# A change to a kernel

A Trainium2 kernel in Tile. Each change is traced through the code before it is run; then its result is given, and at the end why.

## The inputs

From the reference program:

~~~python
kernel_name = 'mk_prb_d1_jaxref_r4_3da668'
~~~

The reference program's inputs, by name, type and shape:

~~~text
L0_attn_x: float32 [4, 1024, 256]
L0_attn_gamma: float32 [256]
L0_attn_W_qkv: float32 [256, 3072]
L0_attn_W_gates: float32 [256, 16]
L0_attn_b_gates: float32 [16]
L0_attn_W_out: float32 [1024, 256]
L0_ffn_wqkv: float32 [2, 256, 1536]
L0_ffn_q_scale: float32 [2, 64]
L0_ffn_k_scale: float32 [2, 64]
L0_ffn_wo: float32 [2, 512, 256]
L0_ffn_ln_g: float32 [2, 256]
L0_ffn_ln_b: float32 [2, 256]
L0_ffn_w1: float32 [2, 256, 1364]
L0_ffn_b1: float32 [2, 1364]
L0_ffn_w2: float32 [2, 682, 256]
L0_ffn_b2: float32 [2, 256]
~~~

## The kernel

This version passes the check below. Parts that the changes do not touch are left out, as marked.

~~~python
from contextlib import ExitStack
import concourse.bass as bass
import concourse.tile as tile
from concourse import mybir
from concourse._compat import with_exitstack
F32 = mybir.dt.float32
AF = mybir.ActivationFunctionType
ALU = mybir.AluOpType
AX = mybir.AxisListType
PSUM = bass.MemoryType.PSUM
P = 128
BATCH = 4
SEQ = 1024
DIM = 256
NC = DIM // P
TB = 256
NT = TB // P
NBLK = SEQ // TB
D = 64
HA = 16
PA = HA // 2
INA = HA * D
WA = 64
GA = 4
DEPTH = 2
HB = 8
PB = HB // 2
INB = HB * D
HID = 682
NM = -(-HID // P)
TAIL = HID - (NM - 1) * P
EPS = 1e-5
BIG = 3.0e38
UNIT = NC * (TB + 1) + 2
N_UNIT = 92
N_GE = 4
N_SMALL = 40
LAG = 2
class Buf:
    __slots__ = ("kind", "left", "end", "slot", "t", "writers", "readers", "base")
    def __init__(self, kind, t=None):
        self.kind, self.t, self.slot = kind, t, None
        self.left, self.end = 0, 0.0
        self.writers, self.readers, self.base = [], [], []
class Op:
    __slots__ = (
        "us", "fn", "bufs", "fresh", "mode", "rank", "lat", "left", "ready", "users", "done",
        "start", "end", "eng", "name", "n",
    )
class Plan:
    LAT = {"PE": 0.25, "DVE": 0.3, "ACT": 0.3, "POOL": 0.3, "SP": 2.0}
    SLACK = {"DVE": 1.2, "POOL": 1.2}
    SWITCH = {"PE": 0.1, "ACT": 1.4}
    TURN = {"PE": 10.0, "ACT": 40.0}
    IDLE = 300.0
    LOOK = 200.0
    def __init__(self, slots, spare):
        self.free = {k: [[0.0, t] for t in ts] for k, ts in slots.items()}
        self.spare = spare
        self.ops = []
        self.rank = 0.0
    def buf(self, kind):
        return Buf(kind)
    def op(self, us, fn, r=(), w=(), a=(), mode=None, lat=None, name=""):
        o = Op()
        o.us, o.fn, o.mode, o.lat, o.name = us, fn, mode, lat, name
        o.rank, o.n = self.rank, len(self.ops)
        if "PE" in us:
            self.rank += us["PE"]
        o.users, o.done, o.ready = [], False, 0.0
        deps = set()
        for b in r:
            deps.update(b.writers)
            b.readers.append(o)
        for b in w:
            deps.update(b.writers, b.readers)
            b.writers, b.readers, b.base = [o], [], [o]
        for b in a:
            deps.update(b.readers, b.base)
            b.writers = b.writers + [o]
        deps.discard(o)
        o.bufs = list({id(b): b for b in (*r, *w, *a)}.values())
        for b in o.bufs:
            b.left += 1
        for d in deps:
            d.users.append(o)
        o.left = len(deps)
        self.ops.append(o)
        return o
    def run(self):
        engines = ("PE", "ACT", "DVE", "POOL", "SP")
        at = dict.fromkeys(engines, 0.0)
        mode = dict.fromkeys(engines)
        waiting = {e: [] for e in engines}
        def enter(o):
            for e in o.us:
                waiting[e].append(o)
        for o in self.ops:
            if not o.left:
# ... lines 100 to 168 left out
    def emit(self):
        for o in self.order:
            o.fn(o.eng)
# ... lines 172 to 197 left out
):
# ... lines 199 to 201 left out
    const = ctx.enter_context(tc.tile_pool(name="const", bufs=1))
    work = ctx.enter_context(tc.tile_pool(name="work", bufs=1))
    psum = ctx.enter_context(tc.tile_pool(name="psum", bufs=1, space=PSUM))
    dram = ctx.enter_context(tc.tile_pool(name="dram", bufs=1, space=bass.MemoryType.DRAM))
    plan = Plan(
        {
            "w": [work.tile([P, UNIT], F32, name=f"w{n}") for n in range(N_UNIT)],
            "g": [work.tile([P, TB], F32, name=f"g{n}") for n in range(N_GE)],
            "s": [work.tile([P, 32], F32, name=f"s{n}") for n in range(N_SMALL)],
            "ps": [psum.tile([P, 512], F32, name=f"ps{n}") for n in range(8)],
# ... lines 212 to 214 left out
    op, buf = plan.op, plan.buf
    def fixed(shape, name):
        return Buf(None, const.tile(shape, F32, name=name))
    def load(dst, src, b, us=2.3, eng="SP"):
        op({eng: 0.3}, lambda e: queue(e).dma_start(dst, src), a=(b,), lat=us, name="load")
    def queue(e):
        return {"SP": nc.sync, "ACT": nc.scalar, "POOL": nc.gpsimd}[e]
    blocks = [(b, g) for b in range(BATCH) for g in range(NBLK)]
    xs = {}
    def load_x(n):
        b, g = blocks[n]
        xs[n] = xb = buf("w")
        op(
            {"SP": 1.1},
            lambda e: nc.sync.dma_start(
                v2(xb, NT, DIM), x[b, g * TB : (g + 1) * TB].rearrange("(i p) f -> p i f", p=P)
            ),
            w=(xb,), name="x",
        )
    def v2(b, m, n):
        return b.t[:, : m * n].rearrange("p (m n) -> p m n", m=m)
    def v3(b, k, m, n):
        return b.t[:, : k * m * n].rearrange("p (k m n) -> p k m n", k=k, m=m)
    load_x(0)
    ident = fixed([P, P], "ident")
    load(ident.t, ident_d, ident, eng="ACT")
    gam = fixed([P, NC], "gam")
    load(gam.t, gamma.rearrange("(c p) -> p c", p=P), gam, eng="ACT")
    def unit(pieces, us=2.3):
        u = buf("w")
        for n, (to, m, of) in enumerate(pieces):
            def bring(e, to=to, m=m, of=of):
                nc.sync.dma_start(u.t[:, to : to + m], of)
            op({"SP": m / 465}, bring, a=(u,), lat=us, name="weights")
        return u
    def attention_weights(n):
        return [
            [
                unit([(0, 512, w_qkv[c * P : (c + 1) * P, at : at + 512])])
                for c in range(NC)
            ]
            for at in (n * INA, n * INA + 512)
        ]
    b_wv, b_wq, b_wk = (attention_weights(n) for n in (2, 0, 1))
    wg = fixed([P, NC, HA], "wg")
    load(wg.t, w_gates.rearrange("(c p) n -> p c n", p=P), wg, eng="ACT")
    bg = fixed([P, HA], "bg")
    load(bg.t, b_gates.partition_broadcast(P), bg, eng="ACT")
    mask_a = fixed([P, 2, P], "mask_a")
    load(mask_a.t, mask_a_d, mask_a, eng="ACT")
    mhalf = fixed([P, 2 * HB], "mhalf")
    op({"POOL": 0.1}, lambda e: nc.gpsimd.memset(mhalf.t, -0.5), w=(mhalf,))
    load_x(1)
    b_wout = [
        unit(
            [(j * DIM, DIM, w_out[(2 * k + j) * P : (2 * k + j + 1) * P, :]) for j in range(2)],
        )
        for k in range(PA // 2)
    ]
    b2r = [fixed([P, DIM], f"b2r{l}") for l in range(DEPTH)]
    for l in range(DEPTH):
        load(b2r[l].t, b2[l].partition_broadcast(P), b2r[l])
    mask_b = fixed([P, 2 * P], "mask_b")
    load(mask_b.t, mask_b_d, mask_b)
    carried = [
        [Buf(None, dram.tile([P, NT * DIM], F32, name=f"c{k}_{n}")) for n in range(len(blocks))]
        for k in range(DEPTH + 1)
    ]
    def store(dst, src, n):
        op(
            {"SP": 1.1}, lambda e: nc.sync.dma_start(dst.t, src.t[:, : NT * DIM]),
            r=(src,), w=(dst,), name="store",
        )
    def fetch(src, b):
        op(
            {"SP": 1.1}, lambda e: nc.sync.dma_start(b.t[:, : NT * DIM], src.t),
            r=(src,), w=(b,), name="fetch",
        )
    def rsqrt(dst, src):
        nc.gpsimd.tensor_tensor(dst, src, mhalf.t[:, : src.shape[1]], ALU.pow)
    COPY = {256: (0.27, 0.342), 512: (0.485, 0.608)}
    def move(dst, src, n, r, w=(), a=(), name="move"):
        def fn(e):
            if e == "ACT":
                nc.scalar.copy(dst(), src())
            else:
                nc.vector.tensor_copy(dst(), src())
        act, dve = COPY[n]
        op({"ACT": act, "DVE": dve}, fn, r=r, w=w, a=a, name=name)
    def whole(b):
        return lambda: b.t[:, :512]
    def transposes(pairs, bank, r, name):
        def fn(e):
            for o, i in pairs():
                nc.tensor.transpose(o, i, ident.t)
        op({"PE": 0.437}, fn, r=(*r, ident), w=(bank,), mode="full", name=name)
    lw = {}
    def load_layer(l):
        full = (NM - 1) * P
        w = lw[l] = {}
        rows = lambda c: slice(c * P, (c + 1) * P)
        w["wqkv"] = [
            [unit([(0, 512, wqkv[l, rows(c), m * INB : (m + 1) * INB])]) for c in range(NC)]
            for m in range(3)
        ]
        w["wo"] = [
            unit([(j * DIM, DIM, wo[l, rows(2 * k + j), :]) for j in range(2)])
            for k in range(PB // 2)
        ]
        w["w1"] = {}
# ... lines 325 to 340 left out
        for k, (n, c) in enumerate((n, c) for n in range(2) for c in range(NC)):
            def last(e, n=n, c=c):
                at = c * P + n * P // 2
                nc.sync.dma_start(
                    e1.t[:, at : at + TAIL], w1[l, rows(c), n * HID + full : (n + 1) * HID]
                )
# ... lines 347 to 362 left out
        w["b1"] = bb = const.tile([P, 2, NM], F32, name=f"b1{l}")
        w["v"] = v = const.tile([P, 2, NC], F32, name=f"v{l}")
        b_vec = w["b_vec"] = Buf(None, 1)
        def put(dst, src):
            op({"SP": 0.45}, lambda e: nc.sync.dma_start(dst, src), a=(b_vec,), name="vectors")
# ... lines 368 to 377 left out
    scs = [const.tile([P, 2, D], F32, name=f"sc{k}") for k in range(2)]
# ... lines 379 to 404 left out
                def fold(e, u=u, k=k):
                    f = scs[k].rearrange("p n d -> p (n d)")
                    nc.gpsimd.tensor_tensor(
                        v2(u, 4, 2 * D), v2(u, 4, 2 * D),
                        f.unsqueeze(1).to_broadcast([P, 4, 2 * D]), ALU.mult,
                    )
                op({"POOL": 1.25}, fold, r=(b_scs[k],), w=(u,), name="fold")
    def first_attention(n, before):
# ... lines 413 to 417 left out
        X = lambda: v2(xb, NT, DIM)
        def stats(e):
            for i in range(NT):
                nc.vector.bn_stats(st.t[:, i * 6 : i * 6 + 6], X()[:, i, :])
                nc.vector.bn_aggr(st.t[:, 12 + 2 * i : 14 + 2 * i], st.t[:, i * 6 : i * 6 + 6])
            nc.vector.tensor_scalar_add(st.t[:, 16:18], var(), EPS)
            nc.vector.reciprocal(st.t[:, 18:20], st.t[:, 16:18])
            nc.vector.scalar_tensor_tensor(
                st.t[:, 18:20], var(), float(DIM), st.t[:, 18:20], ALU.mult, ALU.mult
            )
            nc.vector.tensor_scalar_max(st.t[:, 18:20], st.t[:, 18:20], 1e-24)
        def var():
            return st.t[:, 12:16].rearrange("p (i s) -> p i s", i=NT)[:, :, 1]
# ... lines 431 to 440 left out
        )
        def normal(e, to, at):
            for i in range(NT):
                {"DVE": nc.vector, "POOL": nc.gpsimd}[e].tensor_scalar(
                    v2(to, NT, DIM)[:, i, :], X()[:, i, :], st.t[:, 12 + 2 * i : 13 + 2 * i],
                    st.t[:, at + i : at + i + 1], ALU.subtract, ALU.mult,
                )
# ... lines 448 to 461 left out
        def scaled(e):
            for c in range(NC):
                at = slice(c * TB, (c + 1) * TB)
                if e == "ACT":
                    nc.scalar.mul(hT.t[:, at], pt.t[:, at], gam.t[:, c : c + 1])
                else:
                    nc.vector.tensor_scalar_mul(hT.t[:, at], pt.t[:, at], gam.t[:, c : c + 1])
        op({"ACT": 0.9, "DVE": 0.95}, scaled, r=(pt, gam), w=(hT,), name="hT")
        H = lambda c, i: hT.t[:, c * TB + i * P : c * TB + (i + 1) * P]
        pg, gate = buf("ps"), buf("s")
        def gates(e):
            for i in range(NT):
                for c in range(NC):
                    nc.tensor.matmul(
                        pg.t[:, i * HA : (i + 1) * HA], H(c, i), wg.t[:, c, :],
                        start=(c == 0), stop=(c == NC - 1),
                    )
        op({"PE": 0.91}, gates, r=(hT, wg), w=(pg,), mode="full", name="gates")
        def gate_in(e):
            nc.vector.tensor_tensor(
                gate.t.rearrange("p (i h) -> p i h", i=NT),
                pg.t[:, : NT * HA].rearrange("p (i h) -> p i h", i=NT),
                bg.t.unsqueeze(1).to_broadcast([P, NT, HA]), ALU.add,
            )
            nc.vector.tensor_scalar_max(gate.t, gate.t, -87.0)
# ... lines 487 to 491 left out
        def gate_out(e):
            nc.vector.tensor_scalar_add(gate.t, gate.t, 1.0)
            nc.vector.reciprocal(gate.t, gate.t)
# ... lines 495 to 500 left out
                def values(e, pv=pv, h=h, i=i):
                    for c in range(NC):
                        nc.tensor.matmul(
                            pv.t, H(c, i), b_wv[h][c].t[:, :512],
                            start=(c == 0), stop=(c == NC - 1),
                        )
# ... lines 507 to 544 left out
        for q4 in range(PA // GA):
            qd, kd = [], []
            for d in range(GA // 2):
                duo = q4 * (GA // 2) + d
                for wn, to in ((0, qd), (1, kd)):
                    pq, u = buf("ps"), buf("w")
                    W = (b_wq, b_wk)[wn][q4]
                    def project(e, pq=pq, duo=duo, W=W):
                        for j in range(2):
                            p = 2 * duo + j
                            for c in range(NC):
                                nc.tensor.matmul(
                                    pq.t[:, j * TB : (j + 1) * TB],
                                    W[c].t[:, p % GA * P : (p % GA + 1) * P],
                                    hT.t[:, c * TB : (c + 1) * TB],
                                    start=(c == 0), stop=(c == NC - 1),
                                )
# ... lines 562 to 570 left out
                            def ends(e, u=u, at=at, f=f, to_f=to_f, d=d):
                                nc.gpsimd.tensor_copy(
                                    v2(f, GA, P)[:, 2 * d : 2 * d + 2, to_f : to_f + WA],
                                    v2(u, 2, TB)[:, :, at : at + WA],
                                )
                            op({"POOL": 0.27}, ends, r=(u,), a=(f,), name="ends")
                    to.append(u)
            for i in range(NT):
                pss = [buf("ps") for _ in range(2)]
                def scores(e, pss=pss, i=i, qd=qd, kd=kd, f=fk[q4]):
                    for u in range(GA):
                        for blk in range(2):
                            at = i * P + blk * WA
                            for j in range(2):
                                r = slice(j * D, (j + 1) * D)
                                nc.tensor.matmul(
                                    pss[j].t[blk * WA : (blk + 1) * WA, u * P : (u + 1) * P],
                                    v2(qd[u // 2], 2, TB)[r, u % 2, at : at + WA],
                                    v2(kd[u // 2], 2, TB)[r, u % 2, at - WA : at + WA]
                                    if at else v2(f, GA, P)[r, u, :],
                                    start=True, stop=True,
                                )
                op({"PE": 0.88}, scores, r=(*qd, *kd, *(() if i else (fk[q4],))), w=pss, mode="rc", name="sa")
                sTs = []
                for j in range(2):
                    s, sm, pp, sT = buf("w"), buf("s"), buf("ps"), buf("w")
                    mk = mask_a.t[:, int(g == 0 and i == 0)]
                    def least(e, s=s, sm=sm, ps=pss[j], mk=mk):
                        for u in range(GA):
                            at = slice(u * P, (u + 1) * P)
                            nc.vector.tensor_tensor_reduce(
                                s.t[:, at], ps.t[:, at], mk, -1.0 / D**0.5, BIG,
                                ALU.add, ALU.min, sm.t[:, u : u + 1],
                            )
                    op({"DVE": 0.85}, least, r=(pss[j], mask_a), w=(s, sm), name="min")
                    def expo(e, s=s, sm=sm):
                        for u in range(GA):
                            at = slice(u * P, (u + 1) * P)
                            nc.scalar.activation(
                                s.t[:, at], s.t[:, at], AF.Exp, bias=sm.t[:, u : u + 1],
                                scale=-1.0, accum_out=sm.t[:, GA + u : GA + u + 1],
                            )
# ... lines 613 to 619 left out
                    )
                    def weigh(e, s=s, sm=sm, q4=q4, i=i, j=j):
                        for u in range(GA):
                            at = slice(u * P, (u + 1) * P)
                            h = i * HA + 2 * (q4 * GA + u) + j
                            nc.gpsimd.tensor_scalar(
                                s.t[:, at], s.t[:, at], sm.t[:, 2 * GA + u : 2 * GA + u + 1],
                                gate.t[:, h : h + 1], ALU.mult, ALU.mult,
                            )
# ... lines 629 to 638 left out
                po, oT = buf("ps"), buf("w")
                def attend(e, po=po, sTs=sTs, q4=q4, i=i):
                    for u in range(GA):
                        for blk, v in enumerate((vss[i][q4], vts[i][q4])):
                            for j in range(2):
                                h = 2 * u + j
                                at = slice(u * P + blk * WA, u * P + (blk + 1) * WA)
                                nc.tensor.matmul(
                                    po.t[j * D : (j + 1) * D, at],
                                    v.t[:, h * D : (h + 1) * D], sTs[j].t[:, at],
                                    start=True, stop=True,
                                )
# ... lines 651 to 666 left out
            def project_out(e, pr=pr, i=i):
                for p in range(PA):
                    u = p % GA
                    nc.tensor.matmul(
                        pr.t[:, :DIM], oTs[i][p // GA].t[:, u * P : (u + 1) * P],
                        v2(b_wout[p // 2], 2, DIM)[:, p % 2, :], start=(p == 0), stop=(p == PA - 1),
                    )
            op({"PE": 3.5}, project_out, r=(*oTs[i], *b_wout), w=(pr,), mode="full", name="pr")
            def add(e, pr=pr, i=i):
                nc.vector.tensor_tensor(X()[:, i, :], pr.t[:, :DIM], X()[:, i, :], ALU.add)
            op({"DVE": 0.345}, add, r=(pr,), w=(xb,), name="acc")
        store(carried[DEPTH][n], xb, n)
    def layer(l, n, before):
# ... lines 680 to 693 left out
        move(
            lambda: v2(y, NC, TB + 1)[:, :, 1:], lambda: v2(pt, NC, TB), 512, r=(pt,), a=(y,),
            name="lift",
        )
        first = TB + 1
        if g:
            y_old = before["y"]
            op(
                {"POOL": 0.18},
                lambda e: nc.gpsimd.tensor_copy(
                    y.t[:, first : first + 1], y_old.t[:, first + TB : first + TB + 1]
                ),
                r=(y_old,), a=(y,),
            )
        else:
            op(
                {"POOL": 0.1},
                lambda e: nc.gpsimd.memset(y.t[:, first : first + 1], 0.0), a=(y,),
            )
        before["y"] = y
        y2 = buf("w")
        for i in range(NT):
            kT_old, vt_old = before.get("kv", (None, None))
            ti = g * NT + i
            cos, sin = turn[0, ti // 4], turn[1, ti // 4]
            ps = [buf("ps") for _ in range(3)]
            for m in range(3):
                def project(e, m=m, p=ps[m], i=i):
                    for c in range(NC):
                        at = 1 + c * TB + i * P
                        nc.tensor.matmul(
                            p.t, y.t[:, at : at + P], w["wqkv"][m][c].t[:, :512],
                            start=(c == 0), stop=(c == NC - 1),
                        )
                op({"PE": 1.72}, project, r=(y, *w["wqkv"][m]), w=(ps[m],), mode="full", name="qkvb")
            vt = buf("w")
            raw = [buf("w") for _ in range(2)]
            for m in range(2):
                move(whole(raw[m]), whole(ps[m]), 512, r=(ps[m],), w=(raw[m],))
            move(whole(vt), whole(ps[2]), 512, r=(ps[2],), w=(vt,))
            nrm, rn = buf("s"), buf("s")
            for m in range(2):
                sq = buf("w")
                op(
                    {"ACT": 0.536},
                    lambda e, sq=sq, m=m, raw=raw: nc.scalar.activation(
                        sq.t[:, :512], raw[m].t[:, :512], AF.Square
# ... lines 741 to 743 left out
                op(
                    {"DVE": 0.595},
                    lambda e, sq=sq, m=m, nrm=nrm: nc.vector.tensor_reduce(
                        nrm.t[:, m * HB : (m + 1) * HB], v2(sq, HB, D), AX.X, ALU.add
                    ),
                    r=(sq,), a=(nrm,), name="ss",
                )
            op(
                {"DVE": 0.18},
                lambda e, nrm=nrm: nc.vector.tensor_scalar_max(
                    nrm.t[:, : 2 * HB], nrm.t[:, : 2 * HB], 1e-24
# ... lines 755 to 757 left out
            op(
                {"POOL": 3.2},
                lambda e, nrm=nrm, rn=rn: rsqrt(rn.t[:, : 2 * HB], nrm.t[:, : 2 * HB]),
                r=(mhalf, nrm), w=(rn,), name="rn",
            )
            op(
                {"DVE": 0.18},
                lambda e, rn=rn: nc.vector.tensor_scalar_mul(rn.t[:, :HB], rn.t[:, :HB], -1.0),
                w=(rn,),
            )
            turned = []
            for m in range(2):
                rot, rc, pT, T = buf("w"), buf("w"), buf("ps"), buf("w")
                def swap(e, rot=rot, m=m, raw=raw, ti=ti, sin=sin):
                    for u in range(2):
                        to, of = slice(u * 32, u * 32 + 32), slice(32 - u * 32, 64 - u * 32)
                        nc.gpsimd.tensor_tensor(
                            v2(rot, HB, D)[:, :, to], v2(raw[m], HB, D)[:, :, of],
                            v3(sin, 4, 2, D)[:, ti % 4, m, to].unsqueeze(1).to_broadcast([P, HB, D // 2]),
                            ALU.mult,
                        )
                op({"POOL": 1.38}, swap, r=(raw[m], sin), w=(rot,), name="rot")
                op(
                    {"DVE": 0.61},
                    lambda e, rc=rc, m=m, raw=raw, ti=ti, cos=cos: nc.vector.tensor_tensor(
                        v2(rc, HB, D), v2(raw[m], HB, D),
                        v3(cos, 4, 2, D)[:, ti % 4, m].unsqueeze(1).to_broadcast([P, HB, D]), ALU.mult,
                    ),
                    r=(raw[m], cos), w=(rc,), name="cos",
                )
                op(
                    {"DVE": 0.61},
                    lambda e, rc=rc, rot=rot: nc.vector.tensor_tensor(
                        rc.t[:, :512], rc.t[:, :512], rot.t[:, :512], ALU.add
                    ),
                    r=(rot,), w=(rc,), name="add",
                )
                if m:
                    op(
                        {"DVE": 0.61},
                        lambda e, rc=rc, rn=rn: nc.vector.tensor_tensor(
                            v2(rc, HB, D), v2(rc, HB, D),
                            rn.t[:, HB : 2 * HB].unsqueeze(2).to_broadcast([P, HB, D]), ALU.mult,
                        ),
                        r=(rn,), w=(rc,), name="kn",
                    )
                transposes(
                    lambda pT=pT, rc=rc: [
                        (pT.t[:, p * P : (p + 1) * P], rc.t[:, p * P : (p + 1) * P])
                        for p in range(PB)
                    ],
                    pT, (rc,), "qkT",
                )
                move(whole(T), whole(pT), 512, r=(pT,), w=(T,))
                turned.append(T)
            qT, kT = turned
            f = 0 if kT_old is not None else 1
            span = slice(f * P, 2 * P)
            po, oT = buf("ps"), buf("w")
            pss = [[buf("ps") for _ in range(2)] for _ in range(2)]
            def scores(e, pss=pss, qT=qT, kTs=(kT_old, kT), f=f):
                for hf in range(2):
                    for u in range(2):
                        p = slice((2 * hf + u) * P, (2 * hf + u + 1) * P)
                        for k in range(f, 2):
                            for j in range(2):
                                r = slice(j * D, (j + 1) * D)
                                nc.tensor.matmul(
                                    pss[hf][j].t[:, u * 2 * P + k * P : u * 2 * P + (k + 1) * P],
                                    qT.t[r, p], kTs[k].t[r, p], start=True, stop=True,
                                )
            op(
                {"PE": 1.9 / (1 + f)}, scores,
                r=(qT, kT, *(() if f else (kT_old,))), w=(*pss[0], *pss[1]), mode="r", name="sb",
            )
            sTs = [[], []]
            for hf in range(2):
                for j in range(2):
                    s, sm, pp, sT = buf("w"), buf("s"), buf("ps"), buf("w")
                    def least(e, s=s, sm=sm, ps=pss[hf][j], hf=hf, j=j, rn=rn, span=span):
                        for u in range(2):
                            h = 4 * hf + 2 * u + j
                            nc.vector.tensor_tensor_reduce(
                                v2(s, 2, 2 * P)[:, u, span], v2(ps, 2, 2 * P)[:, u, span],
                                mask_b.t[:, span], rn.t[:, h : h + 1], BIG,
                                ALU.add, ALU.min, sm.t[:, u : u + 1],
                            )
                    op({"DVE": 0.82}, least, r=(pss[hf][j], mask_b, rn), w=(s, sm), name="min")
                    def expo(e, s=s, sm=sm, span=span):
                        for u in range(2):
                            nc.scalar.activation(
                                v2(s, 2, 2 * P)[:, u, span], v2(s, 2, 2 * P)[:, u, span], AF.Exp,
                                bias=sm.t[:, u : u + 1], scale=-1.0,
                                accum_out=sm.t[:, 2 + u : 3 + u],
                            )
                    op({"ACT": 1.0}, expo, w=(s, sm), mode="exp", name="exp")
                    op(
                        {"DVE": 0.16},
                        lambda e, sm=sm: nc.vector.reciprocal(sm.t[:, 4:6], sm.t[:, 2:4]),
                        w=(sm,),
                    )
                    def weigh(e, s=s, sm=sm, span=span):
                        for u in range(2):
                            nc.gpsimd.tensor_scalar(
                                v2(s, 2, 2 * P)[:, u, span], v2(s, 2, 2 * P)[:, u, span],
                                sm.t[:, 4 + u : 5 + u], 1.0, ALU.mult, ALU.mult,
                            )
                    op({"POOL": 0.92}, weigh, r=(sm,), w=(s,), name="weigh")
                    transposes(
                        lambda pp=pp, s=s, f=f: [
                            (
                                v3(pp, 2, 2, P)[:, u, k, :],
                                v3(s, 2, 2, P)[:, u, k, :],
                            )
                            for u in range(2) for k in range(f, 2)
                        ],
                        pp, (s,), "sT",
                    )
                    move(
                        lambda sT=sT, f=f: v3(sT, 2, 2, P)[:, :, f:, :],
                        lambda pp=pp, f=f: v3(pp, 2, 2, P)[:, :, f:, :], 512 // (1 + f),
                        r=(pp,), w=(sT,),
                    )
                    sTs[hf].append(sT)
            def attend(e, po=po, sTs=sTs, vs=(vt_old, vt), f=f):
                for hf in range(2):
                    for u in range(2):
                        p = 2 * hf + u
                        for j in range(2):
                            h = slice((2 * p + j) * D, (2 * p + j + 1) * D)
                            for k in range(f, 2):
                                nc.tensor.matmul(
                                    po.t[j * D : (j + 1) * D, p * P : (p + 1) * P],
                                    vs[k].t[:, h], v3(sTs[hf][j], 2, 2, P)[:, u, k, :],
                                    start=(k == f), stop=(k == 1),
                                )
            op(
                {"PE": 1.8 / (1 + f)}, attend,
                r=(*sTs[0], *sTs[1], vt, *(() if f else (vt_old,))), w=(po,), mode="c", name="ob",
            )
            move(whole(oT), whole(po), 512, r=(po,), w=(oT,))
            before["kv"] = (kT, vt)
            pw = buf("ps")
            def project_out(e, pw=pw, oT=oT):
                for p in range(PB):
                    nc.tensor.matmul(
                        pw.t[:, :DIM], oT.t[:, p * P : (p + 1) * P], v2(w["wo"][p // 2], 2, DIM)[:, p % 2, :],
                        start=(p == 0), stop=(p == PB - 1),
                    )
            op({"PE": 1.76}, project_out, r=(oT, *w["wo"]), w=(pw,), mode="full", name="pw")
            op(
                {"DVE": 0.345},
                lambda e, pw=pw, i=i: nc.vector.tensor_tensor(
                    v3(y2, 2, NT, P)[:, :, i, :], v2(pw, 2, P), v3(xb, NT, 2, P)[:, i], ALU.add
                ),
                r=(pw, xb), a=(y2,), name="y2",
# ... lines 914 to 916 left out
        S = lambda: v2(sh, NT, P)
        y2_old = before.get("y2")
        def shift(e):
            nc.sync.dma_start(S()[0:1, 1, :], v3(y2, 2, NT, P)[P - 1 :, 1, 0, :])
            for lo, hi in ((0, P - 16), (P - 16, P - 1)):
                nc.sync.dma_start(S()[lo + 1 : hi + 1], v3(y2, 2, NT, P)[lo:hi, 1])
# ... lines 923 to 956 left out
        def stats(e, h):
            for i in range(NT):
                of = v3(y2, 2, NT, P)[:, 0, i, :] if h == 0 else S()[:, i, :]
                nc.vector.bn_stats(st_at(i, h), of)
            if h:
                for i in range(NT):
                    nc.vector.bn_aggr(
                        st.t[:, 24 + 2 * i : 26 + 2 * i], st.t[:, 12 * i : 12 * i + 12]
                    )
                var = st.t[:, 24:28].rearrange("p (i s) -> p i s", i=NT)[:, :, 1]
                nc.vector.tensor_scalar_add(st.t[:, 28:30], var, EPS)
# ... lines 968 to 972 left out
            def normal(e, h=h):
                for i in range(NT):
                    of = v3(y2, 2, NT, P)[:, 0, i, :] if h == 0 else S()[:, i, :]
                    nc.vector.tensor_scalar(
                        v3(nn, NT, 2, P)[:, i, h, :], of, mean(i), rstd(i),
                        ALU.subtract, ALU.mult,
                    )
# ... lines 980 to 991 left out
        def affine(e):
            for c in range(NC):
                at = slice(c * TB, (c + 1) * TB)
                g_, b_ = w["v"][:, 0, c : c + 1], w["v"][:, 1, c : c + 1]
                if e == "ACT":
                    nc.scalar.activation(
                        d.t[:, at], pd.t[:, at], AF.Identity, bias=b_, scale=g_
                    )
                else:
                    nc.vector.tensor_scalar(d.t[:, at], pd.t[:, at], g_, b_, ALU.mult, ALU.add)
# ... lines 1002 to 1012 left out
            def up(e, pf=pf, m=m, tail=tail):
                for n_ in (0,) if tail else (1, 0):
                    for c in range(NC):
                        if tail:
                            wt = w["w1e"].t[:, c * P : (c + 1) * P]
                        else:
                            u, at, step = w["w1"][n_, m]
                            wt = u.t[:, c * step + at : c * step + at + P]
                        nc.tensor.matmul(
                            pf.t[:, n_ * TB : (n_ + 1) * TB], wt, d.t[:, c * TB : (c + 1) * TB],
                            start=(c == 0), stop=(c == NC - 1),
                        )
# ... lines 1025 to 1028 left out
            def gelu(e, pf=pf, ge=ge, m=m, tail=tail, k=k):
                u = P // 2 if tail else 0
                at = slice(0, TB) if tail else slice(TB, 2 * TB)
                nc.scalar.activation(
                    ge.t[:k], pf.t[u : u + k, at], AF.Gelu, bias=w["b1"][u : u + k, 1, m : m + 1]
                )
            op({"ACT": 0.39}, gelu, r=(pf, w["b_vec"]), w=(ge,), mode="gelu", name="gelu")
            def gated(e, pf=pf, ge=ge, m=m, k=k):
                nc.vector.scalar_tensor_tensor(
                    gT[m // 2].t[:k, (m % 2) * TB : (m % 2 + 1) * TB], pf.t[:k, :TB],
                    w["b1"][:k, 0, m : m + 1], ge.t[:k], ALU.add, ALU.mult,
                )
# ... lines 1041 to 1047 left out
            def down(e, pz=pz, i=i):
                for m in range(NM):
                    at = (m % 2) * TB + i * P
                    nc.tensor.matmul(
                        pz.t[:, :DIM], gT[m // 2].t[:, at : at + P], v2(w["w2"][m // 2], 2, DIM)[:, m % 2, :],
                        start=(m == 0), stop=(m == NM - 1),
                    )
# ... lines 1055 to 1081 left out
    def go_on(n):
        while len(begun) > n:
            for _ in begun.pop(0):
                pass
    for l in range(DEPTH):
        if l:
            load_rotation(l)
        for n in range(len(blocks)):
            if n % NBLK == 0:
                before = {}
            if l == 0 and n == len(blocks) // 2:
                load_layer(1)
            begun.append(layer(l, n, before))
            next(begun[-1])
            go_on(LAG)
    go_on(0)
    plan.run()
    plan.emit()
def _constants():
    import numpy as np
    f = np.float32
    p = np.arange(P)[:, None]
    def band(n, w):
        c = np.arange(n)[None, :]
        return np.where((c >= p) & (c <= p + w), f(0), f(-1e30)).astype(f)
    def block_band():
        c, r = np.arange(2 * WA)[None, :], p % WA
        at = (c >= r) & (c <= r + WA)
        first = at & ((p >= WA) | (c >= WA))
        return np.where(np.stack([at, first], 1), f(0), f(-1e30)).astype(f)
    half = np.arange(0, D, 2, dtype=f)
    inv_freq = f(1) / f(10000) ** (half / f(D))
    t = np.arange(SEQ, dtype=f)
    freqs = t[:, None] * inv_freq[None, :]
    base = (half + f(0.4 * D)) / f(1.4 * D)
    power = (t - f(SEQ // 2)) / f(P // 2)
    scale = base[None, :] ** power[:, None]
    cos, sin = np.cos(freqs), np.sin(freqs)
    ways = (scale * f(8), f(1) / scale)
    def laid(parts):
        a = np.stack(parts, 1).astype(f)
        return np.ascontiguousarray(a.reshape(SEQ // P, P, 2, D).transpose(1, 0, 2, 3))
    return {
        "ident": np.eye(P, dtype=f),
        "mask_a": block_band(),
        "mask_b": band(2 * P, P),
        "cos": laid([np.concatenate([cos * s, cos * s], 1) for s in ways]),
        "sin": laid([np.concatenate([-sin * s, sin * s], 1) for s in ways]),
    }
_INS = [
    "L0_attn_x", "L0_attn_gamma", "L0_attn_W_qkv", "L0_attn_W_gates", "L0_attn_b_gates",
    "L0_attn_W_out", "L0_ffn_wqkv", "L0_ffn_q_scale", "L0_ffn_k_scale", "L0_ffn_wo",
    "L0_ffn_ln_g", "L0_ffn_ln_b", "L0_ffn_w1", "L0_ffn_b1", "L0_ffn_w2", "L0_ffn_b2",
]
_OUTS = [((BATCH, SEQ, DIM), "float32")]
def kernel(**inputs):
# ... lines 1138 to 1141 left out
    from concourse.bass_utils import run_bass_kernel_spmd as _run
    nc = _bacc.Bacc("TRN2", target_bir_lowering=False, num_devices=1)
    given = {f"in_{n}_dram": _np.ascontiguousarray(inputs[n]) for n in _INS}
    given.update({f"const_{n}_dram": a for n, a in _constants().items()})
    args = [
        nc.dram_tensor(n, a.shape, _mybir.dt.from_np(a.dtype), kind="ExternalInput").ap()
        for n, a in given.items()
    ]
    for i, (shape, dtype) in enumerate(_OUTS):
        dt = _mybir.dt.from_np(_np.dtype(dtype))
        args.append(nc.dram_tensor(f"out_{i}_dram", shape, dt, kind="ExternalOutput").ap())
# ... lines 1153 to 1158 left out
~~~

## The check

Each version is built for the chip and then run in the instruction-level simulator with its race detector on. The run must end, and the outputs must be finite and agree with the reference within bounds. A version can fail by a data race, a semaphore race, a deadlock, NaN or inf, wrong values, a read of memory that it has not written, or a refusal by the build. The simulator fills memory that was never written with NaN and refuses most reads of bytes that still belong to an earlier tile. Tile gives a tile its slot at its first write; tiles of one tag take their slots in the order in which the code first writes them, while other ready work may be reordered; a deadlock over slots is found when the kernel is built.

## Change 1, to the kernel above

~~~diff
--- before.py
+++ after.py
@@ -26,6 +26,7 @@
 HB = 8
 PB = HB // 2
 INB = HB * D
+WB = 3 * D
 HID = 682
 NM = -(-HID // P)
 TAIL = HID - (NM - 1) * P
@@ -274,7 +275,7 @@
     b2r = [fixed([P, DIM], f"b2r{l}") for l in range(DEPTH)]
     for l in range(DEPTH):
         load(b2r[l].t, b2[l].partition_broadcast(P), b2r[l])
-    mask_b = fixed([P, 2 * P], "mask_b")
+    mask_b = fixed([P, 2, 2, WB], "mask_b")
     load(mask_b.t, mask_b_d, mask_b)
     carried = [
         [Buf(None, dram.tile([P, NT * DIM], F32, name=f"c{k}_{n}")) for n in range(len(blocks))]
@@ -292,7 +293,7 @@
         )
     def rsqrt(dst, src):
         nc.gpsimd.tensor_tensor(dst, src, mhalf.t[:, : src.shape[1]], ALU.pow)
-    COPY = {256: (0.27, 0.342), 512: (0.485, 0.608)}
+    COPY = {256: (0.27, 0.342), 384: (0.375, 0.475), 512: (0.485, 0.608)}
     def move(dst, src, n, r, w=(), a=(), name="move"):
         def fn(e):
             if e == "ACT":
@@ -303,11 +304,11 @@
         op({"ACT": act, "DVE": dve}, fn, r=r, w=w, a=a, name=name)
     def whole(b):
         return lambda: b.t[:, :512]
-    def transposes(pairs, bank, r, name):
+    def transposes(pairs, bank, r, name, us=0.437):
         def fn(e):
             for o, i in pairs():
                 nc.tensor.transpose(o, i, ident.t)
-        op({"PE": 0.437}, fn, r=(*r, ident), w=(bank,), mode="full", name=name)
+        op({"PE": us}, fn, r=(*r, ident), w=(bank,), mode="full", name=name)
     lw = {}
     def load_layer(l):
         full = (NM - 1) * P
@@ -713,7 +714,6 @@
         before["y"] = y
         y2 = buf("w")
         for i in range(NT):
-            kT_old, vt_old = before.get("kv", (None, None))
             ti = g * NT + i
             cos, sin = turn[0, ti // 4], turn[1, ti // 4]
             ps = [buf("ps") for _ in range(3)]
@@ -731,6 +731,21 @@
             for m in range(2):
                 move(whole(raw[m]), whole(ps[m]), 512, r=(ps[m],), w=(raw[m],))
             move(whole(vt), whole(ps[2]), 512, r=(ps[2],), w=(vt,))
+            first, last = g == 0 and i == 0, g == NBLK - 1 and i == NT - 1
+            kx, vs, vt_old = before.get("kv", (None, None, vt))
+            if first:
+                kx, vs = [buf("w") for _ in range(2)], buf("w")
+                op({"POOL": 0.3}, lambda e, s=vs: nc.gpsimd.memset(s.t[:D, :512], 0.0), a=(vs,))
+            kx_next, vs_next = [] if last else [buf("w") for _ in range(2)], buf("w")
+            for to, of, b_ in ((D, 0, vs), (0, D, vs_next)):
+                op(
+                    {"SP": 0.55},
+                    lambda e, to=to, of=of, s=b_, f=vt: nc.sync.dma_start(
+                        s.t[to : to + D, :512], f.t[of : of + D, :512]
+                    ),
+                    r=(vt,), a=(b_,), name="vs",
+                )
+            before["kv"] = (kx_next, vs_next, vt)
             nrm, rn = buf("s"), buf("s")
             for m in range(2):
                 sq = buf("w")
@@ -765,9 +780,8 @@
                 lambda e, rn=rn: nc.vector.tensor_scalar_mul(rn.t[:, :HB], rn.t[:, :HB], -1.0),
                 w=(rn,),
             )
-            turned = []
             for m in range(2):
-                rot, rc, pT, T = buf("w"), buf("w"), buf("ps"), buf("w")
+                rot, rc, pT = buf("w"), buf("w"), buf("ps")
                 def swap(e, rot=rot, m=m, raw=raw, ti=ti, sin=sin):
                     for u in range(2):
                         to, of = slice(u * 32, u * 32 + 32), slice(32 - u * 32, 64 - u * 32)
@@ -808,95 +822,129 @@
                     ],
                     pT, (rc,), "qkT",
                 )
-                move(whole(T), whole(pT), 512, r=(pT,), w=(T,))
-                turned.append(T)
-            qT, kT = turned
-            f = 0 if kT_old is not None else 1
-            span = slice(f * P, 2 * P)
-            po, oT = buf("ps"), buf("w")
+                if m == 0:
+                    qT = buf("w")
+                    move(whole(qT), whole(pT), 512, r=(pT,), w=(qT,))
+                    continue
+                for us, at in ((kx, P), (kx if first else kx_next, 0)):
+                    for hf, u in enumerate(us):
+                        move(
+                            lambda u=u, at=at: v2(u, 2, 2 * P)[:, :, at : at + P],
+                            lambda pT=pT, hf=hf: v2(pT, PB, P)[:, 2 * hf : 2 * hf + 2, :],
+                            256, r=(pT,), a=(u,),
+                        )
+            if first and not last:
+                for hf, u in enumerate(kx_next):
+                    move(
+                        lambda u=u: v2(u, 2, 2 * P)[:, :, :P],
+                        lambda pT=pT, hf=hf: v2(pT, PB, P)[:, 2 * hf : 2 * hf + 2, :],
+                        256, r=(pT,), a=(u,),
+                    )
             pss = [[buf("ps") for _ in range(2)] for _ in range(2)]
-            def scores(e, pss=pss, qT=qT, kTs=(kT_old, kT), f=f):
+            def scores(e, pss=pss, qT=qT, kx=kx):
                 for hf in range(2):
                     for u in range(2):
-                        p = slice((2 * hf + u) * P, (2 * hf + u + 1) * P)
-                        for k in range(f, 2):
+                        for blk in range(2):
+                            at = (2 * hf + u) * P + blk * D
                             for j in range(2):
                                 r = slice(j * D, (j + 1) * D)
-                                nc.tensor.matmul(
-                                    pss[hf][j].t[:, u * 2 * P + k * P : u * 2 * P + (k + 1) * P],
-                                    qT.t[r, p], kTs[k].t[r, p], start=True, stop=True,
-                                )
+                                parts = ((2 * P, 0, P), (WB, P, D)) if u else ((0, 0, WB),)
+                                for to, of, m in parts:
+                                    of += blk * D
+                                    nc.tensor.matmul(
+                                        pss[hf][j].t[blk * D : (blk + 1) * D, to : to + m],
+                                        qT.t[r, at : at + D],
+                                        v2(kx[hf], 2, 2 * P)[r, u, of : of + m],
+                                        start=True, stop=True,
+                                    )
             op(
-                {"PE": 1.9 / (1 + f)}, scores,
-                r=(qT, kT, *(() if f else (kT_old,))), w=(*pss[0], *pss[1]), mode="r", name="sb",
-            )
+                {"PE": 1.35}, scores, r=(qT, *kx), w=(*pss[0], *pss[1]), mode="rc", name="sb",
+            )
+            mk = lambda u, first=first: mask_b.t[:, int(first), u, :]
             sTs = [[], []]
             for hf in range(2):
                 for j in range(2):
                     s, sm, pp, sT = buf("w"), buf("s"), buf("ps"), buf("w")
-                    def least(e, s=s, sm=sm, ps=pss[hf][j], hf=hf, j=j, rn=rn, span=span):
+                    def least(e, s=s, sm=sm, ps=pss[hf][j], hf=hf, j=j, rn=rn, mk=mk):
                         for u in range(2):
                             h = 4 * hf + 2 * u + j
                             nc.vector.tensor_tensor_reduce(
-                                v2(s, 2, 2 * P)[:, u, span], v2(ps, 2, 2 * P)[:, u, span],
-                                mask_b.t[:, span], rn.t[:, h : h + 1], BIG,
+                                v2(s, 2, WB)[:, u], v2(ps, 2, WB)[:, u],
+                                mk(u), rn.t[:, h : h + 1], BIG,
                                 ALU.add, ALU.min, sm.t[:, u : u + 1],
                             )
-                    op({"DVE": 0.82}, least, r=(pss[hf][j], mask_b, rn), w=(s, sm), name="min")
-                    def expo(e, s=s, sm=sm, span=span):
+                    op({"DVE": 0.69}, least, r=(pss[hf][j], mask_b, rn), w=(s, sm), name="min")
+                    def expo(e, s=s, sm=sm):
                         for u in range(2):
                             nc.scalar.activation(
-                                v2(s, 2, 2 * P)[:, u, span], v2(s, 2, 2 * P)[:, u, span], AF.Exp,
+                                v2(s, 2, WB)[:, u], v2(s, 2, WB)[:, u], AF.Exp,
                                 bias=sm.t[:, u : u + 1], scale=-1.0,
                                 accum_out=sm.t[:, 2 + u : 3 + u],
                             )
-                    op({"ACT": 1.0}, expo, w=(s, sm), mode="exp", name="exp")
+                    op({"ACT": 0.89}, expo, w=(s, sm), mode="exp", name="exp")
                     op(
                         {"DVE": 0.16},
                         lambda e, sm=sm: nc.vector.reciprocal(sm.t[:, 4:6], sm.t[:, 2:4]),
                         w=(sm,),
                     )
-                    def weigh(e, s=s, sm=sm, span=span):
+                    def weigh(e, s=s, sm=sm):
                         for u in range(2):
                             nc.gpsimd.tensor_scalar(
-                                v2(s, 2, 2 * P)[:, u, span], v2(s, 2, 2 * P)[:, u, span],
+                                v2(s, 2, WB)[:, u], v2(s, 2, WB)[:, u],
                                 sm.t[:, 4 + u : 5 + u], 1.0, ALU.mult, ALU.mult,
                             )
-                    op({"POOL": 0.92}, weigh, r=(sm,), w=(s,), name="weigh")
+                    op({"POOL": 0.9}, weigh, r=(sm,), w=(s,), name="weigh")
                     transposes(
-                        lambda pp=pp, s=s, f=f: [
-                            (
-                                v3(pp, 2, 2, P)[:, u, k, :],
-                                v3(s, 2, 2, P)[:, u, k, :],
-                            )
-                            for u in range(2) for k in range(f, 2)
+                        lambda pp=pp, s=s: [
+                            (pp.t[:, k * P : (k + 1) * P], s.t[:, k * P : (k + 1) * P])
+                            for k in range(3)
                         ],
-                        pp, (s,), "sT",
+                        pp, (s,), "sT", us=0.33,
                     )
                     move(
-                        lambda sT=sT, f=f: v3(sT, 2, 2, P)[:, :, f:, :],
-                        lambda pp=pp, f=f: v3(pp, 2, 2, P)[:, :, f:, :], 512 // (1 + f),
+                        lambda sT=sT: sT.t[:, : 3 * P], lambda pp=pp: pp.t[:, : 3 * P], 384,
                         r=(pp,), w=(sT,),
                     )
                     sTs[hf].append(sT)
-            def attend(e, po=po, sTs=sTs, vs=(vt_old, vt), f=f):
+            po, oT = [buf("ps") for _ in range(2)], buf("w")
+            def attend(e, po=po, sTs=sTs, vs=vs, vs_next=vs_next, vt=vt, vt_old=vt_old):
+                def to(hf, u, blk, j):
+                    at = hf * P + blk * D
+                    return po[u].t[j * D : (j + 1) * D, at : at + D]
+                def head(hf, u, j):
+                    h = 4 * hf + 2 * u + j
+                    return slice(h * D, (h + 1) * D)
                 for hf in range(2):
                     for u in range(2):
-                        p = 2 * hf + u
-                        for j in range(2):
-                            h = slice((2 * p + j) * D, (2 * p + j + 1) * D)
-                            for k in range(f, 2):
+                        for blk, v in enumerate((vt_old, vs)):
+                            at = 2 * u * P + blk * D
+                            for j in range(2):
                                 nc.tensor.matmul(
-                                    po.t[j * D : (j + 1) * D, p * P : (p + 1) * P],
-                                    vs[k].t[:, h], v3(sTs[hf][j], 2, 2, P)[:, u, k, :],
-                                    start=(k == f), stop=(k == 1),
+                                    to(hf, u, blk, j), v.t[:, head(hf, u, j)],
+                                    sTs[hf][j].t[:, at : at + D],
+                                    start=(hf == 0 and blk == 0), stop=False,
+                                )
+                for hf in range(2):
+                    for blk in range(2):
+                        at = P + blk * D
+                        for u in range(2):
+                            r = slice(u * D, (u + 1) * D)
+                            v = vt if u == blk else vs if u else vs_next
+                            for j in range(2):
+                                nc.tensor.matmul(
+                                    to(hf, u, blk, j), v.t[r, head(hf, u, j)],
+                                    sTs[hf][j].t[r, at : at + D],
+                                    start=False, stop=(hf == 1 and blk == 1),
                                 )
             op(
-                {"PE": 1.8 / (1 + f)}, attend,
-                r=(*sTs[0], *sTs[1], vt, *(() if f else (vt_old,))), w=(po,), mode="c", name="ob",
-            )
-            move(whole(oT), whole(po), 512, r=(po,), w=(oT,))
-            before["kv"] = (kT, vt)
+                {"PE": 1.8}, attend, r=(*sTs[0], *sTs[1], vt, vt_old, vs, vs_next), w=po, mode="c",
+                name="ob",
+            )
+            for u in range(2):
+                move(
+                    lambda oT=oT, u=u: v3(oT, 2, 2, P)[:, :, u, :],
+                    lambda po=po, u=u: v2(po[u], 2, P), 256, r=(po[u],), a=(oT,),
+                )
             pw = buf("ps")
             def project_out(e, pw=pw, oT=oT):
                 for p in range(PB):
@@ -1101,9 +1149,12 @@
     import numpy as np
     f = np.float32
     p = np.arange(P)[:, None]
-    def band(n, w):
-        c = np.arange(n)[None, :]
-        return np.where((c >= p) & (c <= p + w), f(0), f(-1e30)).astype(f)
+    def half_tiles():
+        c, r = np.arange(WB)[None, :], p % D
+        at = (c >= r) & (c <= r + P)
+        first = at & (c >= np.where(p >= D, D, P))
+        m = np.where(np.stack([at, first], 1), f(0), f(-1e30)).astype(f)
+        return np.stack([m, np.roll(m, D, 2)], 2)
     def block_band():
         c, r = np.arange(2 * WA)[None, :], p % WA
         at = (c >= r) & (c <= r + WA)
@@ -1124,7 +1175,7 @@
     return {
         "ident": np.eye(P, dtype=f),
         "mask_a": block_band(),
-        "mask_b": band(2 * P, P),
+        "mask_b": half_tiles(),
         "cos": laid([np.concatenate([cos * s, cos * s], 1) for s in ways]),
         "sin": laid([np.concatenate([-sin * s, sin * s], 1) for s in ways]),
     }
~~~

### Trace

1. The hunks, in order.
- `WB = 3 * D` = 192 is new.
- `mask_b` becomes `[P, 2, 2, WB]`.
- `COPY` gains a 384 entry, and `transposes` gains a cost argument.
- In `layer`, the old `before.get("kv")` line goes. The added lines assign `first`, `last`, `kx`, `vs`, `kx_next`, `vs_next`, `vt_old`, with a memset and two SBUF-to-SBUF DMAs.
- K transposes now go into the `kx` units instead of one `T`.
- `scores` writes 64-row blocks of `pss[hf][j]`. `least`, `expo`, `weigh`, the transposes and the move work on 2 x 192 columns.
- `attend` uses two banks `po[u]`, and `oT` is filled by two moves.
- `half_tiles` replaces `band`.

2. Mask shape. `at` is [128, 192], the stack on axis 1 gives [128, 2, 192], and the second stack on axis 2 gives [128, 2, 2, 192], equal to the tile. Row p = 64*blk + r allows window columns r to r+128, which is the old `c >= p` and `c <= p + w` shifted by 64*blk. For the first tile the old code used only absolute columns from 128 on. The new bound is 128 for blk 0 and 64 for blk 1, the same keys. `np.roll(m, D, 2)` puts window columns 128..191 at 0..63 and 0..127 at 64..191.

3. Scores columns. For u=0 the part is `(0, 0, WB)`: PSUM columns 0..191 take keys blk*64 to blk*64+191, ending at 255 at most. For u=1, columns 256..383 take window keys 0..127 and columns 192..255 take window keys 128..191. This is the rolled order of step 2, and 384 columns fit one bank. Does a row tile share a bank with the other? Row slice `r` depends on j, and so does bank `pss[hf][j]`, so each row tile has its own bank. The PSUM page of the Trainium skill forbids two different row tiles in one bank at once; this layout respects that.

4. K units. For n=0, i=0 (`first`), `kx` is two fresh units. The move loop writes columns 128.. and 0.. of each half, then the extra loop writes `kx_next` at 0..127. At i=1, `kx` is that `kx_next`; its upper half is written at P and a new `kx_next` gets the lower half. At g=3, i=1, `kx_next` is `[]`, so the `zip`-like enumerate does nothing. `[] if last else [...], buf("w")` parses as a two-tuple. All 512 columns of each `kx` are written before `scores`.

5. V units. `vs` has rows 64..127 from `vt[0:64]` and rows 0..63 from the previous `vt[64:128]`, or zeros for the first tile. `vs_next` rows 0..63 come from `vt[64:128]`. On the first tile `vt_old` defaults to `vt`, whose values are finite and meet weights of zero through the mask. The last `vs_next` is read only in rows 0..63, which are written.

6. `attend`. The transposed chunks are k=0: u=0 keys 0..127; k=2 (column 256): u=1 keys 0..127; k=1: u=0 keys 128..191 on partitions 0..63 and u=1 on 64..127. The first loop reads `at = 2 * u * P + blk * D`, chunks 0 and 2. For blk 0 the keys are `vt_old`; for blk 1 they are old 64..127 and new 0..63, which is `vs`. The second loop needs new keys 64*blk onward on partitions 64*u: u=blk gives `vt[r]`; u=1, blk=0 gives `vs[64:128]`; u=0, blk=1 gives `vs_next[0:64]`. All match.

7. Accumulation flags in `po[u]`. `start` is true only at hf=0, blk=0, once for each j. Per the PSUM page, that clears the whole bank over the quadrants written, here 64j..64j+63. Later first writes at blk=1 and hf=1 find clear bits and overwrite; the second loop then adds. Row tile u writes only bank `po[u]`, so row tiles stay in separate banks here too. The move into `oT` puts (hf, u) at column (2*hf+u)*128, as `project_out` expects.

8. New names against older closures. `first` already exists in `layer`: `first = TB + 1` = 257, just above the `if g:`. The functions that use it are `lambda e: nc.gpsimd.memset(y.t[:, first : first + 1], 0.0)` and the copy `y.t[:, first : first + 1], y_old.t[:, first + TB : first + TB + 1]`. Neither binds `first` as a default. When do they run? `op` only stores `fn`; `emit` calls `o.fn(o.eng)`, and `plan.emit()` stands after all `layer` generators have been exhausted by `go_on(0)`. A closure therefore sees the final value of `first`.

9. That final value. The loop `for i in range(NT)` runs i=0, 1 in the same function and executes `first, last = g == 0 and i == 0, ...`. After i=1 it is False for every block. `y.t[:, False : False + 1]` is column 0. So for g=0 the memset zeroes column 0. For g=1..3 the copy takes `y_old` column 256 into column 0. The new lambda `mk` binds `first=first` and is safe; the two old lambdas are not.

10. Who else writes column 257? The lift writes `v2(y, NC, TB + 1)[:, :, 1:]`, columns 1..256 and 258..513. Nothing printed writes 257. Who reads it? `project` uses `at = 1 + c * TB + i * P`; c=1, i=0 gives columns 257..384. So 257 is the previous token's half of the channels for the first token of each block, in all 16 blocks of both layers, and it feeds Q, K and V.

11. What does 257 hold? `y` takes a "w" unit, one of 92 persistent tiles handed out again by the plan, so the bytes belong to the same tile and not to an earlier one. Nearly all earlier uses (x, weights, `hT`, scores) fill 512 columns, 257 included, with finite values. By the first `layer` block, loads and attention have used many units; the slot choice in `run` is left out. A never-used unit would give NaN instead, which is less likely for all y buffers.

12. Effect size. One contraction input set of 128 channels is stale at the first token of each 256-token block. Its Q, K and V are wrong, and 128 later tokens attend to it. Block 0 of a sequence should see zero there and the others the previous token. The error is far above rounding.

13. Weighing. The new attention arithmetic, masks, banks and flags hold as traced. The certain fault is the rebinding of `first`, which displaces the shift column on every schedule. The forecast is finite but wrong outputs, with NaN from an unwritten column as the lesser alternative.

Verdict before the run: it gives wrong values (chance of passing: 4 in 100).

### Result

The version read memory that it had not written, or went out of bounds.

~~~text
RuntimeError: Attempt to read data for sbuf tensor w85_153 (id: 84) accessed memory that's partially uninitialized
~~~

## Trying a fix

Steps 8 to 11 found it: the stored lambdas see the rebound `first`. The message's `w85_153` (id 84) is likely a unit held as `y` whose column 257 nothing wrote, the never-used unit that step 11 thought less likely. Renaming the new flag also protects any left-out use of the old one.

~~~diff
--- before.py
+++ after.py
@@ -732,7 +732,7 @@
                 move(whole(raw[m]), whole(ps[m]), 512, r=(ps[m],), w=(raw[m],))
             move(whole(vt), whole(ps[2]), 512, r=(ps[2],), w=(vt,))
-            first, last = g == 0 and i == 0, g == NBLK - 1 and i == NT - 1
+            opening, last = g == 0 and i == 0, g == NBLK - 1 and i == NT - 1
             kx, vs, vt_old = before.get("kv", (None, None, vt))
-            if first:
+            if opening:
                 kx, vs = [buf("w") for _ in range(2)], buf("w")
                 op({"POOL": 0.3}, lambda e, s=vs: nc.gpsimd.memset(s.t[:D, :512], 0.0), a=(vs,))
@@ -827,5 +827,5 @@
                     move(whole(qT), whole(pT), 512, r=(pT,), w=(qT,))
                     continue
-                for us, at in ((kx, P), (kx if first else kx_next, 0)):
+                for us, at in ((kx, P), (kx if opening else kx_next, 0)):
                     for hf, u in enumerate(us):
                         move(
@@ -834,5 +834,5 @@
                             256, r=(pT,), a=(u,),
                         )
-            if first and not last:
+            if opening and not last:
                 for hf, u in enumerate(kx_next):
                     move(
@@ -861,5 +861,5 @@
                 {"PE": 1.35}, scores, r=(qT, *kx), w=(*pss[0], *pss[1]), mode="rc", name="sb",
             )
-            mk = lambda u, first=first: mask_b.t[:, int(first), u, :]
+            mk = lambda u, opening=opening: mask_b.t[:, int(opening), u, :]
             sTs = [[], []]
             for hf in range(2):
~~~

With `first` left at 257, the memset and the copy again fill the column that `project` reads, on every schedule. The rename adds no tile, operation or dependency. What remains is a second fault hidden by the first: the open accumulation groups in `po[u]`, or a name such as `last` or `vs` shared with left-out lines. The masks, key windows and value halves recount correctly, so a pass is likely. Chance of passing: 88 in 100.

The patched version passed the check.

The pass confirms that restoring column 257 removes the refused read; the groups in `po[u]` raised nothing. It does not show which buffer held `w85_153`, and the patched version was not run on a chip. The try says "the never-used unit"; a unit used before only as `y` would also lack column 257. The rename cures the fault and gives up nothing; binding `first=first` in the two old lambdas would do too, if no left-out closure reads `first`; that was not run.

## Why change 1 failed

The deciding rule is Python's late binding, seen in the code: a stored closure reads a local of the enclosing function when it is called, and `plan.emit()` calls it last. Before the change nothing printed in `layer` reassigned `first` after `first = TB + 1`, so the missing default was harmless. A chip would be harmed too (not run): by the code, the first token of each block takes leftover bytes.

The trace in hindsight. Steps 8 to 10 reached the cause; step 11 chose the wrong symptom: "Nearly all earlier uses ... fill 512 columns, 257 included, with finite values." That does not show that every unit serving as `y` had column 257 written. There are 32 `y` buffers (16 blocks in each of 2 layers) drawn from `N_UNIT = 92` units, and a single one without it is enough to end the run. Step 11 also said such a unit "would give NaN instead", although the check lists a read of memory that the version has not written as a failure of its own. With column 257 left without a writer, the unwritten read should have been ranked above wrong values. The trace named no second fault, and the patched version, which keeps its masks, K and V units and accumulation flags, passed.

To carry over. When a change assigns a new local inside a function whose closures run later, search that function for the same name and list the closures that do not bind it. When a write is displaced this way, ask first whether the bytes it used to fill were ever written.
